# A change to a kernel

A Trainium2 kernel in raw Bass. Each change is traced through the code before it is run; then its result is given, and at the end why.

## The inputs

From the reference program:

~~~python
kernel_name = 'mk_dlrm_tower_d1_rec_r8_a99a77'
~~~

The reference program's inputs, by name, type and shape:

~~~text
dense_ctx: float32 [2048, 16]
ids: int32 [2048, 32]
tbl_0: float32 [125000, 64]
tbl_1: float32 [1000, 64]
tbl_2: float32 [1000, 64]
tbl_3: float32 [1000, 64]
tbl_4: float32 [12500, 64]
tbl_5: float32 [1250, 64]
tbl_6: float32 [12500, 64]
tbl_7: float32 [1250, 64]
tbl_8: float32 [1250, 64]
tbl_9: float32 [1000, 64]
tbl_10: float32 [1000, 64]
tbl_11: float32 [125000, 64]
tbl_12: float32 [12500, 64]
tbl_13: float32 [125000, 64]
tbl_14: float32 [12500, 64]
tbl_15: float32 [1000, 64]
tbl_16: float32 [1000, 64]
tbl_17: float32 [12500, 64]
tbl_18: float32 [12500, 64]
tbl_19: float32 [12500, 64]
tbl_20: float32 [1250, 64]
tbl_21: float32 [12500, 64]
tbl_22: float32 [1000, 64]
tbl_23: float32 [1000, 64]
tbl_24: float32 [1250, 64]
tbl_25: float32 [1000, 64]
tbl_26: float32 [1000, 64]
tbl_27: float32 [1000, 64]
tbl_28: float32 [1250, 64]
tbl_29: float32 [1250, 64]
tbl_30: float32 [1250, 64]
tbl_31: float32 [1000, 64]
W_top1: float32 [512, 512]
b_top1: float32 [512]
W_top2: float32 [512, 256]
b_top2: float32 [256]
W_top3: float32 [256, 1]
L0_rec_w: float32 [496, 64, 64]
~~~

## The kernel

This version passes the check below. Lines that stand in the diff are not repeated here, as marked.

~~~python
from contextlib import ExitStack
import concourse.bass as bass
from concourse import mybir
# ... lines 4 to 112 stand in the diff
    LOW, UP = slice(0, EMBED), slice(EMBED, P)
    with ExitStack() as stack:
        def sb(name, shape, dt=F32):
            return stack.enter_context(nc.sbuf_tensor(name, shape, dt))
        def sem(name):
            return stack.enter_context(nc.semaphore(name))
        const_sb = sb("const_sb", [P, const.shape[1]])
# ... lines 120 to 145 stand in the diff
        gathered = [sem(f"gathered{s}") for s in range(G_SLOTS)]
# ... lines 147 to 152 stand in the diff
        reduced = sem("reduced")
        z_out = sem("z_out")
# ... lines 155 to 169 stand in the diff
            pool.nop(nofuse=True)
            def gather(n, k):
                t, m = n // DUOS, DUOS - 1 - n % DUOS
# ... lines 173 to 398 stand in the diff
    from concourse.bass_utils import run_bass_kernel_spmd
    nc = bacc.Bacc("TRN2", target_bir_lowering=False, num_devices=1)
    a = {k: np.asarray(v) for k, v in inputs.items()}
    const = np.zeros((P, P + 122), np.float32)
    const[:, :P] = np.eye(P, dtype=np.float32)
    const[:EMBED, P + 30] = 1
    const[EMBED:, P + 31] = 1
# ... lines 406 to 432 stand in the diff
        "b2": a["b_top2"].reshape(HID2 // P, P).T,
        "ctx": a["dense_ctx"].T,
    }
    for f in range(FIELDS):
        arrays[f"tbl_{f}"] = a[f"tbl_{f}"]
    arrays = {f"in_{k}": np.ascontiguousarray(v) for k, v in arrays.items()}
    ap = {k: nc.dram_tensor(k, v.shape, mybir.dt.from_np(v.dtype), kind="ExternalInput").ap()
          for k, v in arrays.items()}
    out = nc.dram_tensor("out_y", (1, BATCH), mybir.dt.float32, kind="ExternalOutput").ap()
    dlrm_tower(nc, ap["in_const"], ap["in_ids"], ap["in_w"], ap["in_w1"], ap["in_w2"], ap["in_w3"], ap["in_b1"],
               ap["in_b2"], ap["in_ctx"], [ap[f"in_tbl_{f}"] for f in range(FIELDS)], out)
    r = run_bass_kernel_spmd(nc, [arrays], core_ids=[0])
    return r.results[0]["out_y"].reshape(BATCH, 1)
~~~

## The check

Each version is built for the chip and then run in the instruction-level simulator with its race detector on. The run must end, and the outputs must be finite and agree with the reference within bounds. A version can fail by a data race, a semaphore race, a deadlock, NaN or inf, wrong values, a read of memory that it has not written, or a refusal by the build. The simulator fills memory that was never written with NaN and refuses most reads of bytes that still belong to an earlier tile.

## Change 1, to the kernel above

~~~diff
--- before.py
+++ after.py
@@ -4,109 +4,168 @@
 BATCH, FIELDS, EMBED, CTX = 2048, 32, 64, 16
 HID1, HID2 = 512, 256
 P = 128
-TILE = 512
-TILES = BATCH // TILE
-SUBS = TILE // P
+FULL, HALF = 512, 256
+WIDTHS = (HALF, FULL, FULL, FULL, HALF)
+TILES = len(WIDTHS)
+FIRST_COL = [sum(WIDTHS[:t]) for t in range(TILES)]
 DUOS, QUADS = FIELDS // 2, FIELDS // 4
-HALF, BLOCK = EMBED // 2, 32
+PART, BLOCK = EMBED // 2, 32
 PAIRS = FIELDS * (FIELDS - 1) // 2
 KTILES = 4
 MLP_STEPS = HID1 // P + HID2 // P + 1
-GATHERS = 16 * 2 * SUBS
-def ahead(n):
-    return 2 if n < 10 else 3 if n < DUOS else G_SLOTS
 def pair_index(i, j):
+    i, j = min(i, j), max(i, j)
     return i * (FIELDS - 1) - i * (i - 1) // 2 + j - i - 1
-def order_pieces():
-    pieces = []
-    for m in range(DUOS - 1, 1, -1):
-        if m % 2 == 0:
-            pieces.append(("duo", m, m + 1))
-        pieces += [("low", m, q) for q in range(QUADS - 1, m // 2, -1)]
-    pieces.insert(len(pieces) - 2, ("duo", 0, 1))
-    return pieces + [("low", m, q) for q in range(QUADS - 1, 0, -1) for m in (1, 0)]
-SECOND = {"duo": "twin", "low": "high"}
-PIECES = order_pieces()
-ROUND = 4
-ROUNDS = 2 * len(PIECES) // ROUND
-UNITS = []
-for _r in range(ROUNDS):
-    _two = PIECES[2 * _r:2 * _r + 2]
-    UNITS += _two + [(SECOND[_k], _a, _b) for _k, _a, _b in _two]
-NUNIT = len(UNITS)
-def duos_of(u):
-    kind, m, q = UNITS[u]
-    return (m, q) if kind in ("duo", "twin") else (m, 2 * q, 2 * q + 1)
-def moved_of(u):
-    kind, m, q = UNITS[u]
-    return (m, q) if kind in ("duo", "twin") else (m,)
-FIRST_OF_DUO = [min(u for u in range(NUNIT) if m in duos_of(u)) for m in range(DUOS)]
-FINAL_OF_DUO = [max(u for u in range(NUNIT) if m in moved_of(u)) for m in range(DUOS)]
-FIRST_OF_QUAD = [min((u for u, (k, _, q) in enumerate(UNITS) if k == "low" and q == Q), default=-1) for Q in range(QUADS)]
-FINAL_OF_QUAD = [max((u for u, (k, _, q) in enumerate(UNITS) if k == "high" and q == Q), default=-1) for Q in range(QUADS)]
-ROUNDS_KT = ROUNDS // KTILES
+def order_groups():
+    low = []
+    for m in range(13, 1, -1):
+        low += [(m, q) for q in range(QUADS - 1, m // 2, -1)]
+    low += [(m, q) for q in range(QUADS - 1, 0, -1) for m in (1, 0)]
+    groups = [("low", low[k:k + 2]) for k in range(0, len(low), 2)]
+    for at, q in ((2, 7), (7, 5), (18, 3), (29, 1)):
+        groups.insert(at, ("star", (q, q - 1)))
+    return groups
+GROUPS = order_groups()
+NGROUP = len(GROUPS)
+SLOTS4 = 4
+def star_units(qa, qb):
+    a, b = [4 * qa + k for k in range(4)], [4 * qb + k for k in range(4)]
+    return [((a[2], (a[0], a[1])), (a[1], (a[0], a[3]))),
+            ((b[0], (b[2], b[3])), (b[1], (b[0], b[3]))),
+            ((b[2], (b[1], b[3])), (a[3], (a[0], a[2])))]
+def rounds_of(t):
+    return NGROUP if WIDTHS[t] == FULL else NGROUP // 2
+def groups_of(t, r):
+    return (r,) if WIDTHS[t] == FULL else (2 * r, 2 * r + 1)
+def steps_of(t, r):
+    if WIDTHS[t] == FULL:
+        return [(r, (p,)) for p in range(4 if GROUPS[r][0] == "low" else 3)]
+    return [(g, (j, j + 2) if GROUPS[g][0] == "low" or j == 0 else (j,)) for g in (2 * r, 2 * r + 1) for j in range(2)]
+ROUND0 = [sum(rounds_of(k) for k in range(t)) for t in range(TILES + 1)]
+ROUNDS = [(t, r) for t in range(TILES) for r in range(rounds_of(t))]
+STEP0 = [0]
+for _t, _r in ROUNDS:
+    STEP0.append(STEP0[-1] + len(steps_of(_t, _r)))
+STEPS = [(g, k) for g, (t, r) in enumerate(ROUNDS) for k in range(len(steps_of(t, r)))]
+ROUNDS_KT = 8
+Z_TILES = [rounds_of(t) // ROUNDS_KT for t in range(TILES)]
+Z0 = [sum(Z_TILES[:t]) for t in range(TILES + 1)]
+def sources(g, p):
+    kind, what = GROUPS[g]
+    if kind == "low":
+        return (what[p % 2][0],)
+    return tuple(side[0] // 2 for side in star_units(*what)[p])
+def duos_needed(g, p):
+    kind, what = GROUPS[g]
+    if kind == "low":
+        m, q = what[p % 2]
+        return (m, 2 * q, 2 * q + 1)
+    return tuple({f // 2 for s, fs in star_units(*what)[p] for f in (s, *fs)})
+def quad_of(g, p):
+    return GROUPS[g][1][p % 2][1] if GROUPS[g][0] == "low" else None
+def tile_steps(t):
+    return [(STEP0[ROUND0[t] + r] + k, g, ps) for r in range(rounds_of(t)) for k, (g, ps) in enumerate(steps_of(t, r))]
+FIRST_DUO = [[min(n for n, g, ps in tile_steps(t) if any(m in duos_needed(g, p) for p in ps)) for m in range(DUOS)] for t in range(TILES)]
+FIRST_SOURCE = [[min(n for n, g, ps in tile_steps(t) if any(m in sources(g, p) for p in ps)) for m in range(DUOS)] for t in range(TILES)]
+FINAL_DUO = [[max(n for n, g, ps in tile_steps(t) for p in ps if m in (sources(g, p) if GROUPS[g][0] == "low" else duos_needed(g, p)))
+              for m in range(DUOS)] for t in range(TILES)]
+FIRST_QUAD = [[min((n for n, g, ps in tile_steps(t) if any(quad_of(g, p) == q for p in ps)), default=-1) for q in range(QUADS)] for t in range(TILES)]
+FINAL_QUAD = [[max((n for n, g, ps in tile_steps(t) if any(quad_of(g, p) == q for p in ps)), default=-1) for q in range(QUADS)] for t in range(TILES)]
+STAR_GROUP = {what[0]: g for g, (kind, what) in enumerate(GROUPS) if kind == "star"}
+FINAL_STAR = [{q: max(n for n, g, ps in tile_steps(t) if g == STAR_GROUP[q]) for q in STAR_GROUP} for t in range(TILES)]
 W_SLOTS, W_PART = 64, 8
 W_PARTS = W_SLOTS // W_PART
+PARTS_TILE = NGROUP * SLOTS4 // W_PART
 MAIN = 3
-P_SLOTS = 16
+P_ROUNDS = 4
 PAST = 3
-LAG = 4
-E_SLOTS = 8
+E_SLOTS, MIX_SLOTS = 8, 4
 Q_SLOTS = 8
 G_SLOTS = 6
-FULL = [r for r in range(ROUNDS) if all(PIECES[2 * r + h][0] == "low" for h in range(2))]
-FOLDS = [(t, r) for t in range(TILES) for r in FULL if (t == TILES - 1 or r not in (9, 17, 25, 29)) and (t < TILES - 1 or r < ROUNDS - 3)]
-POOL_GATHERS = 4
-def z_row(u, x, n):
-    r, p = divmod(u, ROUND)
-    kt, rr = divmod(r, ROUNDS_KT)
-    return kt * P + 32 * (2 * (p % 2) + x) + 4 * rr + n + (2 if UNITS[u][0] == "twin" else 0)
-def w1_rows():
-    rows, ctx = [0] * (KTILES * P), 0
-    for u, (kind, m, q) in enumerate(UNITS):
-        for x in range(2):
-            for n in range(4 if kind in ("low", "high") else 2):
-                if kind == "twin" and n == x:
-                    rows[z_row(u, x, n)] = PAIRS + ctx
+def foldable(t, r):
+    return all(GROUPS[g][0] == "low" for g in groups_of(t, r))
+UNFOLDED = {0: range(16), 1: range(20), 2: (6, 14, 22, 28), 3: (6, 14, 22, 28), 4: range(13, 16)}
+FOLDS = [(t, r) for t, r in ROUNDS if foldable(t, r) and r not in UNFOLDED[t]]
+def z_place(t, g):
+    if WIDTHS[t] == FULL:
+        return g // ROUNDS_KT, g % ROUNDS_KT, g // ROUNDS_KT
+    k, rr = divmod(g // 2, ROUNDS_KT)
+    return k, rr, 2 * k + g % 2
+def z_row(rr, p, x, n, star):
+    return 32 * (2 * (p % 2) + x) + 4 * rr + n + (2 if star and p >= 2 else 0)
+def w1_rows(t):
+    rows = [0] * (KTILES * P)
+    ctx = 0
+    for g, (kind, what) in enumerate(GROUPS):
+        _, rr, kt = z_place(t, g)
+        if kind == "low":
+            for p, (m, q) in enumerate(what):
+                for x in range(2):
+                    for n in range(4):
+                        rows[kt * P + z_row(rr, p, x, n, False)] = pair_index(2 * m + x, 4 * q + n)
+        else:
+            for p, unit in enumerate(star_units(*what)):
+                for x, (s, fs) in enumerate(unit):
+                    for n, f in enumerate(fs):
+                        rows[kt * P + z_row(rr, p, x, n, True)] = pair_index(s, f)
+            for x in range(2):
+                for n in range(2):
+                    rows[kt * P + z_row(rr, 3, x, n, True)] = PAIRS + ctx
                     ctx += 1
-                elif kind == "twin":
-                    k = q if x == 0 else m
-                    rows[z_row(u, x, n)] = pair_index(2 * k, 2 * k + 1)
-                else:
-                    rows[z_row(u, x, n)] = pair_index(2 * m + x, 2 * q + n if kind == "duo" else 4 * q + n)
     return rows
-W1_ROWS = w1_rows()
-CTX_ROWS = [[(z % P, W1_ROWS[z] - PAIRS) for z in range(kt * P, kt * P + P) if W1_ROWS[z] >= PAIRS] for kt in range(KTILES)]
-DUO_ROUNDS = (-9, -7, -5, -3, -1, 1, 3, 5, 7, 9, 11, 13, 15, 17, 19, 21)
-MLP_ROUNDS = (6, 10, 14, 18, 22, 26, 30)
+STARS = [g for g in range(NGROUP) if GROUPS[g][0] == "star"]
+STEADY = (-6, -4, -3, -1, 0, 2, 3, 4, 7, 9, 11, 13, 15, 18, 20, 22)
+DUO_AT = {1: (-4, -2, -1, 0, 0, 2, 3, 4, 7, 9, 11, 13, 16, 18, 20, 22), 2: STEADY, 3: STEADY, 4: (-8, -7, -6, -5, -4, -3, -2, -1, 0, 2, 3, 4, 6, 7, 8, 9)}
+MLP_AT = {1: (5, 9, 13, 17, 21, 25, 29), 2: (5, 9, 13, 17, 21, 25, 29), 3: (5, 9, 13, 17, 21, 25, 29), 4: (4, 5, 6, 8, 10, 11, 12)}
 def order_events():
     due = {}
+    def put(n, event):
+        due.setdefault(n, []).append(event)
     for t in range(TILES):
-        for j, r in enumerate(DUO_ROUNDS):
+        at = {}
+        for j in range(DUOS):
             m = DUOS - 1 - j
-            at = t * NUNIT + ROUND * r if t else min(FIRST_OF_DUO[m] - (j > 6), ROUND * (r + 1) if j > 12 else NUNIT)
-            due.setdefault(at, []).append(("duo", t, m))
+            n = max(FIRST_DUO[t][m] - 1, 0) if t == 0 else min(STEP0[ROUND0[t] + DUO_AT[t][j]], FIRST_DUO[t][m])
+            at[m] = max(n, at.get(m + 1, 0))
+            put(at[m], ("duo", t, m))
+        for q in range(QUADS - 1, -1, -1):
+            g = STAR_GROUP[q if q % 2 else q + 1]
+            star = g if WIDTHS[t] == FULL else g // 2
+            lead = (2 if WIDTHS[t] == FULL else 0) + q % 2
+            put(max(STEP0[max(ROUND0[t] + star - lead, 0)], at[2 * q]), ("mix", t, q))
         if t:
-            for n, r in enumerate(MLP_ROUNDS):
-                due.setdefault(t * NUNIT + ROUND * r, []).append(("mlp", t - 1, n))
+            for n, r in enumerate(MLP_AT[t]):
+                put(STEP0[ROUND0[t] + r], ("mlp", t - 1, n))
     ev = []
-    for t in range(TILES):
-        for u in range(NUNIT):
-            ev += due.get(t * NUNIT + u, [])
-            ev.append(("unit", t, u))
-            if u % ROUND == LAG - 1:
-                r = t * ROUNDS + u // ROUND - PAST
-                if r >= 0:
-                    ev.append(("reduce", r // ROUNDS, r % ROUNDS))
-                    if r % ROUNDS_KT == ROUNDS_KT - 1:
-                        ev.append(("z", r // ROUNDS, r % ROUNDS // ROUNDS_KT))
-    ev += [("reduce", TILES - 1, ROUNDS - k) for k in range(PAST, 0, -1)] + [("z", TILES - 1, KTILES - 1)]
+    for G, (t, r) in enumerate(ROUNDS):
+        for k in range(len(steps_of(t, r))):
+            ev += due.get(STEP0[G] + k, [])
+            ev.append(("step", G, k))
+        ev.append(("end", G, 0))
+        if G >= PAST:
+            ev.append(("reduce", G - PAST, 0))
+            pt, pr = ROUNDS[G - PAST]
+            if pr % ROUNDS_KT == ROUNDS_KT - 1:
+                ev.append(("z", pt, pr // ROUNDS_KT))
+    ev += [("reduce", len(ROUNDS) - k, 0) for k in range(PAST, 0, -1)] + [("z", TILES - 1, Z_TILES[-1] - 1)]
     return ev + [("mlp", TILES - 1, n) for n in range(MLP_STEPS)]
 EVENTS = order_events()
-EVICTED = {}
+EVICTED, MIXED = {}, {}
 for _e in EVENTS:
     if _e[0] in ("duo", "mlp"):
         EVICTED[_e] = len(EVICTED) + 1
+    elif _e[0] == "mix":
+        MIXED[_e] = len(MIXED) + 1
+def duo_number(t, m):
+    return DUOS * t + DUOS - 1 - m
+def gathers(t):
+    return 2 * WIDTHS[t] // P
+GATHERED = {}
+_count = [0] * G_SLOTS
+for _n in range(TILES * DUOS):
+    _count[_n % G_SLOTS] += 16 * gathers(_n // DUOS)
+    GATHERED[_n] = _count[_n % G_SLOTS]
+FREE_ROUNDS, FREE_GATHERS = 36, 188
 def dlrm_tower(nc, const, ids, wsrc, w1, w2, w3, b1, b2, ctx_t, tables, out):
     F32, I32 = mybir.dt.float32, mybir.dt.int32
     ALU, ACT = mybir.AluOpType, mybir.ActivationFunctionType
@@ -120,26 +179,26 @@
         ident = const_sb[:, 0:P]
         sel_duo = const_sb[:, P:P + 62]
         sel_quad = const_sb[:, P + 62:P + 122]
-        idx = sb("idx", [P, TILES, FIELDS * SUBS], I32)
-        emb = sb("emb", [P, G_SLOTS, SUBS, P])
-        e_t = sb("e_t", [P, E_SLOTS, TILE])
-        quad_t = sb("quad_t", [P, Q_SLOTS, 2, TILE])
+        idx = sb("idx", [P, BATCH // P, FIELDS], I32)
+        emb = sb("emb", [P, G_SLOTS, FULL // P, P])
+        e_t = sb("e_t", [P, E_SLOTS + MIX_SLOTS, FULL])
+        quad_t = sb("quad_t", [P, Q_SLOTS, 2, FULL])
         w_sb = sb("w_sb", [P, W_SLOTS, P])
-        prod = sb("prod", [P, 2 * P_SLOTS, TILE])
-        y_sb = sb("y_sb", [1, TILE])
-        z_sb = sb("z_sb", [P, 2, KTILES, TILE])
-        h1 = sb("h1", [P, HID1 // P, TILE])
-        h2 = sb("h2", [P, HID2 // P, TILE])
+        prod = sb("prod", [P, 8 * P_ROUNDS, FULL])
+        z_sb = sb("z_sb", [P, 2, KTILES, FULL])
+        h1 = sb("h1", [P, HID1 // P, FULL])
+        h2 = sb("h2", [P, HID2 // P, FULL])
         w1_sb = sb("w1_sb", [P, KTILES, HID1])
         w2_sb = sb("w2_sb", [P, HID1 // P, HID2])
         w3_sb = sb("w3_sb", [P, HID2 // P])
         b1_sb = sb("b1_sb", [P, HID1 // P])
         b2_sb = sb("b2_sb", [P, HID2 // P])
-        main_ps = stack.enter_context(nc.psum_tensor("main_ps", [P, 2 * MAIN, TILE], F32))
-        z_ps = stack.enter_context(nc.psum_tensor("z_ps", [P, TILE], F32))
-        x_ps = stack.enter_context(nc.psum_tensor("x_ps", [P, TILE], F32))
+        main_ps = stack.enter_context(nc.psum_tensor("main_ps", [P, 2 * MAIN, FULL], F32))
+        z_ps = stack.enter_context(nc.psum_tensor("z_ps", [P, FULL], F32))
+        x_ps = stack.enter_context(nc.psum_tensor("x_ps", [P, FULL], F32))
         const_in = sem("const_in")
         mlp_in = sem("mlp_in")
+        w1_in = sem("w1_in")
         ctx_in = sem("ctx_in")
         idx_in = [sem("idx_first"), sem("idx_rest")]
         w_in = [sem(f"w_in{k}") for k in range(W_PARTS)]
@@ -147,6 +206,7 @@
         transposed = sem("transposed")
         kept = sem("kept")
         evicted = sem("evicted")
+        mixed = sem("mixed")
         mains = sem("mains")
         products = sem("products")
         dma_folded = [sem(f"dma_folded{k}") for k in range(4)]
@@ -155,15 +215,31 @@
         mlp_ps = sem("mlp_ps")
         y_out = sem("y_out")
         block = stack.enter_context(nc.Block())
-        def duo_number(t, m):
-            return DUOS * t + DUOS - 1 - m
-        def e_duo(t, m, n=1):
-            s = duo_number(t, m) % E_SLOTS
-            return e_t[:, s:s + n, :]
+        def e_place(t, m):
+            j = DUOS - 1 - m
+            return (j % E_SLOTS, 0) if WIDTHS[t] == FULL else (j // 2, HALF * (j % 2))
+        def e_duo(t, m):
+            s, c = e_place(t, m)
+            return e_t[:, s, c:c + WIDTHS[t]]
+        def mix(t, k):
+            return e_t[:, E_SLOTS + k, 0:WIDTHS[t]]
+        def two_of_e(t, first, second):
+            (s0, c0), (s1, c1) = first, second
+            flat = e_t[:, :, :].rearrange("p s n -> p (s n)")
+            a, b = s0 * FULL + c0, s1 * FULL + c1
+            return bass.AP(e_t, a, [list(flat.ap[0]), [b - a, 2], [1, WIDTHS[t]]])
+        def star_operand(t, qa, qb, p):
+            if p == 0:
+                return two_of_e(t, e_place(t, 2 * qa), (E_SLOTS, 0))
+            if p == 1:
+                return two_of_e(t, e_place(t, 2 * qb + 1), (E_SLOTS + 1, 0))
+            return two_of_e(t, (E_SLOTS + 2, 0), (E_SLOTS + 3, 0))
         def quad_slot(t, q):
             return ((QUADS - 1) * t + QUADS - 1 - q) % Q_SLOTS
         def mlp_bank(t, n):
-            return main_ps[:, n, :] if t == TILES - 1 and n < 2 * MAIN else x_ps[:, :]
+            return main_ps[:, n, 0:WIDTHS[t]] if t == TILES - 1 and n < 2 * MAIN else x_ps[:, 0:WIDTHS[t]]
+        def prod_tile(G, p, x):
+            return 8 * (G % P_ROUNDS) + 2 * p + x
         @block.gpsimd
         def _(pool):
             pool.wait_ge(idx_in[0], 16)
@@ -173,226 +249,302 @@
                 if n == DUOS and k == 0:
                     pool.wait_ge(idx_in[1], 16)
                     pool.nop(nofuse=True)
-                if n >= ahead(n) and k == 0:
-                    pool.wait_ge(transposed, n - ahead(n) + 1)
+                if n >= G_SLOTS and k == 0:
+                    pool.wait_ge(transposed, n - G_SLOTS + 1)
                     pool.nop(nofuse=True)
-                odd, s = divmod(k, SUBS)
-                f = 2 * m + odd
+                odd, s = divmod(k, WIDTHS[t] // P)
+                f, row = 2 * m + odd, FIRST_COL[t] // P + s
                 pool.indirect_dma_start(
                     out=emb[:, n % G_SLOTS, s, odd * EMBED:(odd + 1) * EMBED], out_offset=None,
-                    in_=tables[f], in_offset=bass.IndirectOffsetOnAxis(
-                        ap=idx[:, t, f * SUBS + s:f * SUBS + s + 1], axis=0),
+                    in_=tables[f], in_offset=bass.IndirectOffsetOnAxis(ap=idx[:, row, f:f + 1], axis=0),
                 ).then_inc(gathered[n % G_SLOTS], 16)
-            def fold(t, r):
-                n = FOLDS.index((t, r))
-                s = 2 * ((NUNIT * t + ROUND * r) % P_SLOTS)
-                pool.wait_ge(products, NUNIT * t + ROUND * (r + 1))
+            def fold(G):
+                n = FOLDS.index(ROUNDS[G])
+                s = prod_tile(G, 0, 0)
+                pool.wait_ge(products, STEP0[G + 1])
                 pool.nop(nofuse=True)
                 pool.dma_start(prod[:, s:s + 4, :].rearrange("p a n -> p (a n)"), prod[:, s + 4:s + 8, :].rearrange("p a n -> p (a n)"),
                                accum_op=ALU.add).then_inc(dma_folded[n % 4], 16)
-            todo = [(n, k) for n in range(TILES * DUOS) for k in range(2 * SUBS)]
-            seen = 0
-            for kind, t, n in EVENTS:
+            todo = [(n, k) for n in range(TILES * DUOS) for k in range(gathers(n // DUOS))]
+            total, seen = len(todo), 0
+            for kind, a, b in EVENTS:
                 if kind == "duo":
-                    seen = duo_number(t, n) + 1
-                elif kind == "unit" and n % ROUND == ROUND - 1:
-                    paced = t > 0 or n > 10 * ROUND
-                    room = len([g for g in todo if g[0] < seen + ahead(g[0])])
-                    for _ in range(min(room, POOL_GATHERS) if paced else room):
+                    while todo and todo[0][0] <= duo_number(a, b):
                         gather(*todo.pop(0))
-                    if (t, n // ROUND) in FOLDS:
-                        fold(t, n // ROUND)
-                    elif paced:
-                        pool.wait_ge(products, NUNIT * t + n + 1)
-                        pool.nop(nofuse=True)
+                    seen = duo_number(a, b) + 1
+                elif kind == "end":
+                    goal = total if a < FREE_ROUNDS else min(total, FREE_GATHERS + 4 * (a + 1 - FREE_ROUNDS))
+                    while total - len(todo) < goal and todo[0][0] < seen + G_SLOTS:
+                        gather(*todo.pop(0))
+                    if ROUNDS[a] in FOLDS:
+                        fold(a)
             for s in range(G_SLOTS):
-                pool.wait_ge(gathered[s], GATHERS * (TILES * DUOS // G_SLOTS))
+                pool.wait_ge(gathered[s], max(GATHERED[n] for n in range(TILES * DUOS) if n % G_SLOTS == s))
         @block.sync
         def _(sp):
-            sp.dma_start(idx[:, 0, :], ids[:, 0, :]).then_inc(idx_in[0], 16)
+            rows0 = WIDTHS[0] // P
+            sp.dma_start(idx[:, 0:rows0, :], ids[:, 0:rows0, :]).then_inc(idx_in[0], 16)
             sp.dma_start(const_sb[:, :], const).then_inc(const_in, 16)
             def load_weights(n):
                 if n >= W_PARTS:
-                    sp.wait_ge(mains, W_PART * (n - W_PARTS + 1))
-                a, s = W_PART * n % NUNIT, W_PART * (n % W_PARTS)
+                    t, k = divmod(n - W_PARTS, PARTS_TILE)
+                    last = ROUND0[t] + (2 * k + 1 if WIDTHS[t] == FULL else k)
+                    sp.wait_ge(mains, STEP0[last + 1])
+                a, s = W_PART * (n % PARTS_TILE), W_PART * (n % W_PARTS)
                 sp.dma_start(w_sb[:, s:s + W_PART, :], wsrc[:, a:a + W_PART, :]).then_inc(w_in[n % W_PARTS], 16)
             load_weights(0)
-            sp.wait_ge(gathered[0], GATHERS)
+            sp.wait_ge(gathered[0], GATHERED[0])
             for n in range(1, W_PARTS):
                 load_weights(n)
-            sp.dma_start(idx[:, 1:, :], ids[:, 1:, :]).then_inc(idx_in[1], 16)
-            for dst, src in ((w1_sb, w1), (w2_sb, w2)):
-                sp.dma_start(dst[:, :, :], src).then_inc(mlp_in, 16)
+            sp.dma_start(idx[:, rows0:, :], ids[:, rows0:, :]).then_inc(idx_in[1], 16)
+            def load_w1(t):
+                sp.dma_start(w1_sb[:, :, :], w1[int(WIDTHS[t] == FULL)]).then_inc(w1_in, 16)
+            load_w1(0)
+            sp.dma_start(w2_sb[:, :, :], w2).then_inc(mlp_in, 16)
             for dst, src in ((w3_sb, w3), (b1_sb, b1), (b2_sb, b2)):
                 sp.dma_start(dst[:, :], src).then_inc(mlp_in, 16)
-            for kind, t, n in EVENTS:
-                if kind == "unit" and n % W_PART == W_PART - 1 and NUNIT * t + n + W_SLOTS < NUNIT * TILES:
-                    load_weights((NUNIT * t + n) // W_PART + W_PARTS)
+            for kind, a, b in EVENTS:
+                if kind == "end":
+                    t, r = ROUNDS[a]
+                    done, each = (r + 1, 2) if WIDTHS[t] == FULL else (r + 1, 1)
+                    n = PARTS_TILE * t + done // each - 1 + W_PARTS
+                    if done % each == 0 and n < PARTS_TILE * TILES:
+                        load_weights(n)
                 elif kind == "z":
-                    if CTX_ROWS[n]:
-                        sp.wait_ge(z_out, KTILES * t + n + 1)
-                    for row, f in CTX_ROWS[n]:
-                        sp.dma_start(z_sb[row:row + 1, t % 2, n, :], ctx_t[f:f + 1, t * TILE:(t + 1) * TILE]).then_inc(ctx_in, 16)
-                elif kind == "mlp" and n == MLP_STEPS - 1:
-                    sp.wait_ge(evicted, EVICTED["mlp", t, n])
-                    sp.dma_start(out[:, t * TILE:(t + 1) * TILE], y_sb[:, :]).then_inc(y_out, 16)
+                    for i, g in enumerate(STARS):
+                        k, rr, _ = z_place(a, g)
+                        if k != b:
+                            continue
+                        sp.wait_ge(z_out, Z0[a] + k + 1)
+                        c = 0 if WIDTHS[a] == FULL else HALF * (g % 2)
+                        for x in range(2):
+                            row, f = z_row(rr, 3, x, 0, True), 4 * i + 2 * x
+                            sp.dma_start(z_sb[row:row + 2, a % 2, k, c:c + WIDTHS[a]],
+                                         ctx_t[f:f + 2, FIRST_COL[a]:FIRST_COL[a] + WIDTHS[a]]).then_inc(ctx_in, 16)
+                elif kind == "mlp":
+                    if b == HID1 // P and a + 1 < TILES and WIDTHS[a + 1] != WIDTHS[a]:
+                        sp.wait_ge(mlp_ps, MLP_STEPS * a + HID1 // P)
+                        load_w1(a + 1)
+                    if b == MLP_STEPS - 1:
+                        sp.wait_ge(evicted, EVICTED["mlp", a, b])
+                        sp.dma_start(out[:, FIRST_COL[a]:FIRST_COL[a] + WIDTHS[a]], h1[0:1, 0, 0:WIDTHS[a]]).then_inc(y_out, 16)
             sp.wait_ge(y_out, 16 * TILES)
         @block.tensor
         def _(pe):
             def transpose_duo(t, m):
                 n = duo_number(t, m)
-                pe.wait_ge(gathered[n % G_SLOTS], GATHERS * (n // G_SLOTS + 1))
+                pe.wait_ge(gathered[n % G_SLOTS], GATHERED[n])
                 before = EVICTED["duo", t, m] - 1
                 if before:
                     pe.wait_ge(evicted, before)
-                for s in range(SUBS):
+                for s in range(WIDTHS[t] // P):
                     last = nc.tensor.transpose(x_ps[:, s * P:(s + 1) * P], emb[:, n % G_SLOTS, s, :], ident)
                 last.then_inc(transposed, 1)
-            def main_products(t, u):
-                kind, m, q = UNITS[u]
-                for d in range(DUOS):
-                    if FIRST_OF_DUO[d] == u:
+            def main_products(G, k):
+                t, r = ROUNDS[G]
+                n = STEP0[G] + k
+                g, ps = steps_of(t, r)[k]
+                for d in range(DUOS - 1, -1, -1):
+                    if FIRST_SOURCE[t][d] == n:
                         if d > 1:
                             pe.wait_ge(kept, (DUOS - 2) * t + DUOS - d)
                         else:
                             pe.wait_ge(evicted, EVICTED["duo", t, d])
-                if u % W_PART == 0:
-                    n = (NUNIT * t + u) // W_PART
-                    pe.wait_ge(w_in[n % W_PARTS], 16 * (n // W_PARTS + 1))
-                done = NUNIT * t + u - MAIN + 1
-                if done > 0:
-                    pe.wait_ge(products, done)
-                slot = 2 * ((NUNIT * t + u) % MAIN)
-                even, odd = (e_duo(t, m + 1), e_duo(t, m)) if kind == "twin" else (e_duo(t, m), e_duo(t, m))
-                nc.tensor.matmul(main_ps[:, slot, :], w_sb[LOW, u % W_SLOTS, :], even[LOW, 0, :], start=True, stop=True)
-                nc.tensor.matmul(main_ps[:, slot + 1, :], w_sb[UP, u % W_SLOTS, :], odd[UP, 0, :], start=True, stop=True)\
-                  .then_inc(mains, 1)
-            def reduce_round(t, r):
-                kt = r // ROUNDS_KT
-                if r % ROUNDS_KT == 0 and KTILES * t + kt > 0:
-                    pe.wait_ge(z_out, KTILES * t + kt)
-                pe.wait_ge(products, NUNIT * t + ROUND * (r + 1))
-                whole = (t, r) not in FOLDS
-                if not whole:
+                if g % 2 == 0 and ps[0] == 0:
+                    part = PARTS_TILE * t + g // 2
+                    pe.wait_ge(w_in[part % W_PARTS], 16 * (part // W_PARTS + 1))
+                if n >= MAIN:
+                    pe.wait_ge(products, n - MAIN + 1)
+                slot = 2 * (n % MAIN)
+                for h, p in enumerate(ps):
+                    kind, what = GROUPS[g]
+                    u = (NGROUP * SLOTS4 * t + SLOTS4 * g + p) % W_SLOTS
+                    if kind == "low":
+                        low = up = what[p % 2][0]
+                    else:
+                        low, up = (side[0] // 2 for side in star_units(*what)[p])
+                    c = slice(HALF * h, HALF * h + WIDTHS[t])
+                    nc.tensor.matmul(main_ps[:, slot, c], w_sb[LOW, u, :], e_duo(t, low)[LOW, :], start=True, stop=True)
+                    last = nc.tensor.matmul(main_ps[:, slot + 1, c], w_sb[UP, u, :], e_duo(t, up)[UP, :], start=True, stop=True)
+                last.then_inc(mains, 1)
+            def reduce_round(G):
+                t, r = ROUNDS[G]
+                k, rr = divmod(r, ROUNDS_KT)
+                if rr == 0 and Z0[t] + k > 0:
+                    pe.wait_ge(z_out, Z0[t] + k)
+                pe.wait_ge(products, STEP0[G + 1])
+                folded = (t, r) in FOLDS
+                if folded:
                     n = FOLDS.index((t, r))
                     pe.wait_ge(dma_folded[n % 4], 16 * (n // 4 + 1))
-                rr = r % ROUNDS_KT
-                for p in range(ROUND if whole else 2):
-                    kind, slot = UNITS[ROUND * r + p][0], 2 * ((NUNIT * t + ROUND * r + p) % P_SLOTS)
-                    for x in range(2):
-                        g = 2 * (p % 2) + x
-                        if kind in ("low", "high"):
-                            lhs = sel_quad[:, 28 - 4 * rr:60 - 4 * rr]
-                        else:
-                            s = 2 * rr + (kind == "twin")
-                            lhs = sel_duo[:, 30 - 2 * s:62 - 2 * s]
-                        last = nc.tensor.matmul(z_ps[32 * g:32 * g + 32, :], lhs, prod[:, slot + x, :], start=(rr == 0 and p < 2),
-                                                stop=(rr == ROUNDS_KT - 1 and p >= 2 * whole))
+                kinds = [GROUPS[g][0] for g in groups_of(t, r)]
+                if len(set(kinds)) == 1:
+                    spans = [(kinds[0], slice(0, FULL))]
+                else:
+                    spans = [(kind, slice(HALF * c, HALF * c + HALF)) for c, kind in enumerate(kinds)]
+                todo = []
+                for p in range(2 if folded else 4):
+                    for kind, c in spans:
+                        if kind == "low" or p < 3:
+                            todo += [(p, x, kind, c) for x in range(2)]
+                for i, (p, x, kind, c) in enumerate(todo):
+                    q = 2 * (p % 2) + x
+                    if kind == "low":
+                        lhs = sel_quad[:, 28 - 4 * rr:60 - 4 * rr]
+                    else:
+                        s = 2 * rr + (p >= 2)
+                        lhs = sel_duo[:, 30 - 2 * s:62 - 2 * s]
+                    final = not any(2 * (pp % 2) + xx == q for pp, xx, _, _ in todo[i + 1:])
+                    last = nc.tensor.matmul(z_ps[32 * q:32 * q + 32, c], lhs, prod[:, prod_tile(G, p, x), c],
+                                            start=(rr == 0 and p < 2), stop=(rr == ROUNDS_KT - 1 and final))
                 last.then_inc(reduced, 1)
             def mlp(t, n):
                 bank = mlp_bank(t, n)
+                width = WIDTHS[t]
                 if t == 0 and n == 0:
-                    pe.wait_ge(mlp_in, 5 * 16)
+                    pe.wait_ge(mlp_in, 4 * 16)
                 if n == 0:
-                    pe.wait_ge(ctx_in, 16 * CTX * (t + 1))
+                    pe.wait_ge(w1_in, 16 * (1 + sum(WIDTHS[k + 1] != WIDTHS[k] for k in range(t))))
+                    pe.wait_ge(ctx_in, 16 * 2 * len(STARS) * (t + 1))
                 pe.wait_ge(evicted, EVICTED["mlp", t, 0] - 1 if t == TILES - 1 and n else EVICTED["mlp", t, n] - 1)
                 if t == TILES - 1:
-                    pe.wait_ge(products, NUNIT * TILES)
-                if n < HID1 // P:
-                    w, x, m = w1_sb, z_sb[:, t % 2], n
-                elif n < MLP_STEPS - 1:
-                    w, x, m = w2_sb, h1, n - HID1 // P
-                else:
-                    w, x, m = w3_sb, h2, 0
-                depth = HID2 // P if x is h2 else KTILES
+                    pe.wait_ge(products, STEP0[-1])
+                depth = HID2 // P if n == MLP_STEPS - 1 else KTILES
                 for k in range(depth):
-                    if n == 0 and k in (0, KTILES - 1):
-                        pe.wait_ge(z_out, KTILES * (t + 1) - (k == 0))
-                    if n == HID1 // P:
-                        pe.wait_ge(evicted, EVICTED["mlp", t, k])
-                    if x is h2:
+                    if n < HID1 // P:
+                        if n == 0 and k == 0:
+                            pe.wait_ge(z_out, Z0[t + 1])
+                        if width == FULL:
+                            rhs = z_sb[:, t % 2, k, :]
+                        else:
+                            rhs = z_sb[:, t % 2, k // 2, HALF * (k % 2):HALF * (k % 2) + HALF]
+                        lhs, dst = w1_sb[:, k, n * P:(n + 1) * P], bank
+                    elif n < MLP_STEPS - 1:
+                        m = n - HID1 // P
+                        if m == 0:
+                            pe.wait_ge(evicted, EVICTED["mlp", t, k])
+                        lhs, rhs, dst = w2_sb[:, k, m * P:(m + 1) * P], h1[:, k, 0:width], bank
+                    else:
                         pe.wait_ge(evicted, EVICTED["mlp", t, HID1 // P + k])
-                        lhs, dst = w3_sb[:, k:k + 1], bank[0:1, :]
-                    else:
-                        lhs, dst = w[:, k, m * P:(m + 1) * P], bank[:, :]
-                    last = nc.tensor.matmul(dst, lhs, x[:, k, :], start=(k == 0), stop=(k == depth - 1))
+                        lhs, rhs, dst = w3_sb[:, k:k + 1], h2[:, k, 0:width], bank[0:1, :]
+                    last = nc.tensor.matmul(dst, lhs, rhs, start=(k == 0), stop=(k == depth - 1))
                 last.then_inc(mlp_ps, 1)
             pe.wait_ge(const_in, 16)
-            for kind, t, n in EVENTS:
+            for kind, a, b in EVENTS:
                 if kind == "duo":
-                    transpose_duo(t, n)
-                elif kind == "unit":
-                    main_products(t, n)
+                    transpose_duo(a, b)
+                elif kind == "step":
+                    main_products(a, b)
                 elif kind == "reduce":
-                    reduce_round(t, n)
+                    reduce_round(a)
                 elif kind == "mlp":
-                    mlp(t, n)
+                    mlp(a, b)
         @block.vector
         def _(dve):
-            for t in range(TILES):
-                for u, (kind, m, q) in enumerate(UNITS):
-                    n = NUNIT * t + u
-                    dve.wait_ge(mains, n + 1)
-                    if n >= P_SLOTS:
-                        dve.wait_ge(reduced, (n - P_SLOTS) // ROUND + 1)
-                    if kind == "twin":
-                        e_q = e_duo(t, q, 2)
-                    elif kind == "duo":
-                        e_q = e_duo(t, q).to_broadcast([P, 2, TILE])
-                    else:
-                        h = int(kind == "high")
-                        if FIRST_OF_QUAD[q] == u:
-                            dve.wait_ge(evicted, EVICTED["duo", t, 2 * q])
-                        e_q = quad_t[:, quad_slot(t, q), h:h + 1, :].to_broadcast([P, 2, TILE])
-                    slot, s = 2 * (n % MAIN), 2 * (n % P_SLOTS)
-                    nc.vector.tensor_tensor(prod[:, s:s + 2, :], main_ps[:, slot:slot + 2, :], e_q, ALU.mult)\
-                      .then_inc(products, 1)
+            for n, (G, k) in enumerate(STEPS):
+                t, r = ROUNDS[G]
+                g, ps = steps_of(t, r)[k]
+                kind, what = GROUPS[g]
+                dve.wait_ge(mains, n + 1)
+                if k == 0 and G >= P_ROUNDS:
+                    dve.wait_ge(reduced, G - P_ROUNDS + 1)
+                slot, j = 2 * (n % MAIN), ps[0] % 2
+                if kind == "star":
+                    if ps[0] == 0:
+                        dve.wait_ge(mixed, MIXED["mix", t, what[1]])
+                    for h, p in enumerate(ps):
+                        c = slice(HALF * (g % 2), HALF * (g % 2) + HALF) if WIDTHS[t] == HALF else slice(0, FULL)
+                        a = prod_tile(G, p, 0)
+                        ins = nc.vector.tensor_tensor(prod[:, a:a + 2, c], main_ps[:, slot:slot + 2, HALF * h:HALF * h + WIDTHS[t]],
+                                                      star_operand(t, *what, p), ALU.mult)
+                elif WIDTHS[t] == FULL:
+                    m, q = what[j]
+                    if FIRST_QUAD[t][q] == n:
+                        dve.wait_ge(evicted, EVICTED["duo", t, 2 * q])
+                    h, a = ps[0] // 2, prod_tile(G, ps[0], 0)
+                    ins = nc.vector.tensor_tensor(prod[:, a:a + 2, :], main_ps[:, slot:slot + 2, :],
+                                                  quad_t[:, quad_slot(t, q), h:h + 1, :].to_broadcast([P, 2, FULL]), ALU.mult)
+                else:
+                    m, q = what[j]
+                    if FIRST_QUAD[t][q] == n:
+                        dve.wait_ge(evicted, EVICTED["duo", t, 2 * q])
+                    s, c = prod_tile(G, 0, 0), HALF * (g % 2)
+                    to = prod[:, s:s + 8, c:c + HALF].rearrange("p (h j x) n -> p j x h n", h=2, j=2)[:, j, :, :, :]
+                    e_q = quad_t[:, quad_slot(t, q), :, 0:HALF].unsqueeze(1).to_broadcast([P, 2, 2, HALF])
+                    ins = nc.vector.tensor_tensor(to, main_ps[:, slot:slot + 2, :].rearrange("p x (h n) -> p x h n", h=2), e_q, ALU.mult)
+                ins.then_inc(products, 1)
         @block.scalar
         def _(act):
             def keep_duo(t, m):
+                width = WIDTHS[t]
                 act.wait_ge(transposed, duo_number(t, m) + 1)
-                past = duo_number(t, m) - E_SLOTS
-                if past >= 0:
-                    act.wait_ge(products, NUNIT * (past // DUOS) + FINAL_OF_DUO[DUOS - 1 - past % DUOS] + 1)
-                last = nc.scalar.activation(e_duo(t, m)[:, 0, :], x_ps[:, :], ACT.Copy)
+                j = DUOS - 1 - m
+                if width == FULL and j >= E_SLOTS:
+                    act.wait_ge(products, FINAL_DUO[t][m + E_SLOTS] + 1)
+                elif t:
+                    slot = e_place(t, m)[0]
+                    before = (slot + E_SLOTS,) if WIDTHS[t - 1] == FULL else (2 * slot, 2 * slot + 1)
+                    act.wait_ge(products, max(FINAL_DUO[t - 1][DUOS - 1 - b] for b in before) + 1)
+                last = nc.scalar.activation(e_duo(t, m), x_ps[:, 0:width], ACT.Copy)
                 q = m // 2
                 if q > 0:
                     last.then_inc(kept, 1)
                     gone, r = divmod((QUADS - 1) * t + QUADS - 1 - q - Q_SLOTS, QUADS - 1)
                     if gone >= 0 and m % 2:
-                        act.wait_ge(products, NUNIT * gone + FINAL_OF_QUAD[QUADS - 1 - r] + 1)
+                        act.wait_ge(products, FINAL_QUAD[gone][QUADS - 1 - r] + 1)
                     for h in range(2):
                         for x in range(2):
-                            rows, to = EMBED * x + HALF * h, EMBED * (m % 2) + BLOCK * x
-                            last = nc.scalar.activation(quad_t[to:to + BLOCK, quad_slot(t, q), h, :], x_ps[rows:rows + HALF, :], ACT.Copy)
+                            rows, to = EMBED * x + PART * h, EMBED * (m % 2) + BLOCK * x
+                            last = nc.scalar.activation(quad_t[to:to + BLOCK, quad_slot(t, q), h, 0:width], x_ps[rows:rows + PART, 0:width], ACT.Copy)
                 last.then_inc(evicted, 1)
-            def z_tile(t, kt):
-                act.wait_ge(reduced, ROUNDS * t + ROUNDS_KT * (kt + 1))
-                if kt == 0 and t > 1:
+            def mix_quad(t, q):
+                first, pair = q % 2 == 1, q if q % 2 else q + 1
+                act.wait_ge(evicted, EVICTED["duo", t, 2 * q])
+                if pair < QUADS - 1:
+                    act.wait_ge(products, FINAL_STAR[t][pair + 2] + 1)
+                elif t:
+                    act.wait_ge(products, FINAL_STAR[t - 1][1] + 1)
+                a, b = e_duo(t, 2 * q), e_duo(t, 2 * q + 1)
+                one, other = (mix(t, 0), mix(t, 3)) if first else (mix(t, 1), mix(t, 2))
+                nc.scalar.activation(one[LOW, :], a[LOW, :], ACT.Copy)
+                nc.scalar.activation(one[UP, :], b[UP, :], ACT.Copy)
+                if first:
+                    nc.scalar.activation(other[LOW, :], a[LOW, :], ACT.Copy)
+                    last = nc.scalar.activation(other[UP, :], b[LOW, :], ACT.Copy)
+                else:
+                    nc.scalar.activation(other[LOW, :], a[UP, :], ACT.Copy)
+                    last = nc.scalar.activation(other[UP, :], b[UP, :], ACT.Copy)
+                last.then_inc(mixed, 1)
+            def z_tile(t, k):
+                act.wait_ge(reduced, ROUND0[t] + ROUNDS_KT * (k + 1))
+                if k == 0 and t > 1:
                     act.wait_ge(mlp_ps, MLP_STEPS * (t - 2) + HID1 // P)
-                nc.scalar.activation(z_sb[:, t % 2, kt, :], z_ps[:, :], ACT.Copy).then_inc(z_out, 1)
+                nc.scalar.activation(z_sb[:, t % 2, k, :], z_ps[:, :], ACT.Copy).then_inc(z_out, 1)
             def mlp(t, n):
+                width = WIDTHS[t]
                 if t == 0 and n == 0:
-                    act.wait_ge(mlp_in, 5 * 16)
+                    act.wait_ge(mlp_in, 4 * 16)
+                if t > 0 and n == 0:
+                    act.wait_ge(y_out, 16 * t)
                 act.wait_ge(mlp_ps, MLP_STEPS * t + n + 1)
                 bank = mlp_bank(t, n)
                 if n < HID1 // P:
-                    ins = nc.scalar.activation(h1[:, n, :], bank[:, :], ACT.Relu, bias=b1_sb[:, n:n + 1])
+                    ins = nc.scalar.activation(h1[:, n, 0:width], bank, ACT.Relu, bias=b1_sb[:, n:n + 1])
                 elif n < MLP_STEPS - 1:
                     m = n - HID1 // P
-                    ins = nc.scalar.activation(h2[:, m, :], bank[:, :], ACT.Relu, bias=b2_sb[:, m:m + 1])
+                    ins = nc.scalar.activation(h2[:, m, 0:width], bank, ACT.Relu, bias=b2_sb[:, m:m + 1])
                 else:
-                    if t > 0:
-                        act.wait_ge(y_out, 16 * t)
-                    ins = nc.scalar.activation(y_sb[:, :], bank[0:1, :], ACT.Copy)
+                    ins = nc.scalar.activation(h1[0:1, 0, 0:width], bank[0:1, :], ACT.Copy)
                 ins.then_inc(evicted, 1)
-            for kind, t, n in EVENTS:
+            for kind, a, b in EVENTS:
                 if kind == "duo":
-                    keep_duo(t, n)
+                    keep_duo(a, b)
+                elif kind == "mix":
+                    mix_quad(a, b)
                 elif kind == "z":
-                    z_tile(t, n)
+                    z_tile(a, b)
                 elif kind == "mlp":
-                    mlp(t, n)
+                    mlp(a, b)
 def kernel(**inputs):
     import numpy as np
     import concourse.bacc as bacc
@@ -406,27 +558,28 @@
     for n in range(4):
         const[BLOCK * n:BLOCK * n + BLOCK, P + 62 + 28 + n] = 1
     pair = a["L0_rec_w"]
-    w = np.zeros((P, NUNIT, P), np.float32)
-    for u, (kind, m, q) in enumerate(UNITS):
-        for x in range(2):
-            rows = slice(EMBED * x, EMBED * x + EMBED)
-            if kind == "duo":
-                for n in range(2):
-                    w[rows, u, EMBED * n:EMBED * n + EMBED] = pair[pair_index(2 * m + x, 2 * q + n)]
-            elif kind == "twin":
-                if x == 0:
-                    w[rows, u, EMBED:] = pair[pair_index(2 * q, 2 * q + 1)]
-                else:
-                    w[rows, u, :EMBED] = pair[pair_index(2 * m, 2 * m + 1)].T
-            else:
-                h = HALF * (kind == "high")
-                for n in range(4):
-                    w[rows, u, BLOCK * n:BLOCK * n + BLOCK] = pair[pair_index(2 * m + x, 4 * q + n)][:, h:h + HALF]
+    def between(s, f):
+        return pair[pair_index(s, f)] if s < f else pair[pair_index(s, f)].T
+    w = np.zeros((P, NGROUP * SLOTS4, P), np.float32)
+    for g, (kind, what) in enumerate(GROUPS):
+        if kind == "low":
+            for p in range(4):
+                (m, q), h = what[p % 2], PART * (p // 2)
+                for x in range(2):
+                    for n in range(4):
+                        w[EMBED * x:EMBED * x + EMBED, SLOTS4 * g + p, BLOCK * n:BLOCK * n + BLOCK] = between(2 * m + x, 4 * q + n)[:, h:h + PART]
+        else:
+            for p, unit in enumerate(star_units(*what)):
+                for x, (s, fs) in enumerate(unit):
+                    for n, f in enumerate(fs):
+                        w[EMBED * x:EMBED * x + EMBED, SLOTS4 * g + p, EMBED * n:EMBED * n + EMBED] = between(s, f)
+    w1 = np.stack([a["W_top1"][w1_rows(WIDTHS.index(width)) if width in WIDTHS else slice(None)].reshape(KTILES, P, HID1).transpose(1, 0, 2)
+                   for width in (HALF, FULL)])
     arrays = {
         "const": const,
-        "ids": a["ids"].reshape(TILES, SUBS, P, FIELDS).transpose(2, 0, 3, 1).reshape(P, TILES, FIELDS * SUBS),
+        "ids": a["ids"].reshape(BATCH // P, P, FIELDS).transpose(1, 0, 2),
         "w": w,
-        "w1": a["W_top1"][W1_ROWS].reshape(KTILES, P, HID1).transpose(1, 0, 2),
+        "w1": w1,
         "w2": a["W_top2"].reshape(HID1 // P, P, HID2).transpose(1, 0, 2),
         "w3": a["W_top3"].reshape(HID2 // P, P).T,
         "b1": a["b_top1"].reshape(HID1 // P, P).T,
~~~

### Trace

1. Hunks in order.
   - Constants: tiles of widths 256, 512, 512, 512, 256; 32 groups (28 low, 4 star); new event tables.
   - Allocations: `e_t` has 12 slots, `prod` 32, `y_sb` is gone, and semaphores `mixed` and `w1_in` are new.
   - Pool: gather pacing and folds by round.
   - SP: weight parts, `w1` reloads, two-row ctx DMAs, output from `h1`.
   - PE: steps with one or two column halves, `z_ps` spans.
   - DVE: star and half-width products.
   - ACT: `mix_quad`, `keep_duo` waits, output into `h1`.
   - Host: weights, ids and two `w1` layouts.

2. Coverage of pairs. Low entries are 2*(1+2+3+4+5+6)=42 plus 14, giving 56, or 28 groups and 448 pairs. Each `star_units` lists all six pairs of both quads, so four stars give 48. The total is 496 = 32*31/2. Context takes 4*4=16 rows. This closes.

3. Do the star operands match? p=0 wants (a0,a1) and (a0,a3): duo 2qa, then mix 0, written `a[LOW]`, `b[UP]`. p=1 wants (b2,b3) and (b0,b3): duo 2qb+1 and mix 1. p=2 wants (b1,b3) and (a0,a2): mix 2 from `a[UP]`,`b[UP]`, mix 3 from `a[LOW]`,`b[LOW]`. Source halves also fit: a2, b0, b2 are even (LOW), and a1, b1, a3 are odd (UP). Transposed weights come from `between`.

4. SBUF bytes per partition: const 1000, idx 2048, emb 12288, e_t 24576, quad_t 32768, w_sb 32768, prod 65536, z_sb 16384, h1 8192, h2 4096, w1 8192, w2 4096, small ones 32. The sum is 211976. The Trainium skill gives 224 less 16 KiB, that is about 208 KiB. It fits by about 800 bytes, and padding four small tensors to 32 bytes stays inside. PSUM is 6+1+1=8 banks.

5. Event order. Star groups sit at 2, 7, 18, 29. First duo needs fall in order: 15,14,13 at g0, 12 at g0, 11 g1, 10 g3, 9 g4, 8 g5, 7 g8, 6 g10, 5 g12, 4 g14, 3 g17, 2 g21, 1 and 0 g24. So the `max` with `at[m+1]` never pushes a duo past its first use. At the first tile border, duo (0,0) is due at `STEP0[12]` and duo (1,15) at `STEP0[16-4]`, the same step. The outer loop puts t=0 first, so duo numbers stay in order. Tile 3's last is round 22, tile 4's first round 24.

6. `e_t` reuse. Full tile, m=7 takes duo 15's slot after `FINAL_DUO`, which counts star g2. Tile 1 slot j waits for tile 0 duos 15-2j and 14-2j; j=4 needs star 18 (half round 9) and is due at tile 1 round 0. Tile 4, j=0 to 7, slots 0 to 3, needs duos 7 to 4 of tile 3, final g18, against events at rounds 24 and later. j=8 needs duo 3, g29, at round 0 of tile 4. No cycle.

7. Mix slots. Full: pair 5 mixes at round 4, after star g2; tile 2 pair 7 mixes at round 31 of tile 1, after g29. Half: pair 5 at round 2 after star round 1; tile 1 pair 7 is due at max(-1,-2), round 15, after star round 14. `mix_quad` waits `evicted` for its own input copies, and DVE waits `mixed` of the even quad, which follows the odd one. Later writers of the sources wait the star's products, hence the mix too.

8. `quad_t`: tile 1 q=6 replaces tile 0 q=7, final g24 (half round 12), with its event at -1. Tile 4 q=6 replaces tile 3 q=7, g24, event at round 26. Both follow.

9. `prod` and folds. DVE at G≥4 waits `reduced` G-3, and round G's reduce waits its fold. Folds n and n+4 lie at least four rounds apart, so `dma_folded[n%4]` has one DMA in flight. A half-width low step writes tiles 4h+2j+x with p=j+2h, as `prod_tile` does. Its operands have three free dimensions each, with one PSUM input. Star p=3 stays unwritten, and the reduce reads `p < 3` only, in that column span.

10. Can a second `start` in one bank wipe `z_ps` bits? The Trainium skill says first_mm clears a whole bank on the quadrants written. Split spans occur at half rounds 1, 3, 9, 14, where rr is 1, 3, 1, 6. Starts occur at rr=0, rounds 0 and 8 (groups 0,1 and 16,17, all low), with one 512-wide span. Thus no split start. In full tiles, g7 is a star with rr=7; `final` closes each quadrant. In half-width steps the main products put up to two starts in separate columns of a bank but never accumulate; data survives.

11. Weights: `load_weights(8)` reuses part 0, waits mains of half round 0. For full tiles it waits round 2k+1. PE waits at `g % 2 == 0 and ps[0] == 0`, and SP issues in matching order; 8 parts of lead avoid a stall. `w1_in` wants 16, 32, 32, 32, 48; SP reloads after a=0 and a=3, after the four hidden-1 matmul groups. `mlp_in` has four DMAs, 64.

12. ctx: 8 DMAs per tile, wait 128(t+1). Tile t+1's first come after its z at round 10, whose ACT copy follows mlp(t,0) at round 4 or 5, so the count cannot be met early. Rows 32*(2+x)+4rr+2 and next match `w1_rows`; half columns follow `g % 2` and PE's `k % 2`.

13. Gathers: n+6 waits `transposed` n+1, itself behind the full `GATHERED` value. Row starts are 0, 2, 6, 10, 14; idx rest is waited at n=16. The total is 512, and the `while` stops on an empty list since goal ≤ total.

14. Output in `h1[0:1, 0]`: written after mlp_ps for step 6, when steps 4 and 5 have read `h1`. The next tile's n=0 waits `y_out` 16t, whose DMA SP issues at an earlier event. This holds for the last tile as well.

15. No fault is found. The riskiest new accesses are the mix slots with the hand-built two-block read, closed by `dve.wait_ge(mixed, ...)` and `FINAL_STAR`. Remaining doubt lies in SBUF's margin of about 800 bytes and builder acceptance of the new patterns. The forecast is a pass.

Verdict before the run: it passes the check (chance of passing: 80 in 100).

### Result

The version passed the check. It also gave the right result on a Trainium2 chip.

## Why change 1 passed

A near version deadlocked:

~~~text
DeadlockException: Deadlock detected!
simulate(): machine quiescent with 5 timeline(s) still parked — deadlock:
  Core 0: PE waits for PL, PL waits for DVE, DVE waits for PE.
  Core 0: PE is stuck at I-3119 (EventSemaphore, just before kernel.py:340): gathered3 (Sem117) is 352 and must be >= 448. PL I-567 (DMACopy, kernel.py:258) would add 16, but comes 3 instructions after I-563, where PL is stuck; 61 more instructions would add to it.
[cut]
~~~

From that version to this one:

~~~diff
--- before.py
+++ after.py
@@ -85,5 +85,5 @@
 def foldable(t, r):
     return all(GROUPS[g][0] == "low" for g in groups_of(t, r))
-UNFOLDED = {0: range(16), 1: range(14), 2: (6, 14, 22, 28), 3: (6, 14, 22, 28), 4: range(13, 16)}
+UNFOLDED = {0: range(16), 1: range(20), 2: (6, 14, 22, 28), 3: (6, 14, 22, 28), 4: range(13, 16)}
 FOLDS = [(t, r) for t, r in ROUNDS if foldable(t, r) and r not in UNFOLDED[t]]
 def z_place(t, g):
@@ -115,7 +115,6 @@
     return rows
 STARS = [g for g in range(NGROUP) if GROUPS[g][0] == "star"]
-DUO_AT = {1: (-4, -2, -1, 0, 0, 2, 3, 4, 7, 9, 11, 13, 15, 17, 19, 21), 2: (-8, -6, -4, -2, 0, 2, 3, 4, 6, 8, 10, 12, 14, 16, 18, 20),
-          3: (-8, -6, -4, -2, 0, 2, 3, 4, 6, 8, 10, 12, 14, 16, 18, 20), 4: (-8, -7, -6, -5, -4, -3, -2, -1, 0, 2, 3, 4, 6, 7, 8, 9)}
-MIX_LEAD = 3
+STEADY = (-6, -4, -3, -1, 0, 2, 3, 4, 7, 9, 11, 13, 15, 18, 20, 22)
+DUO_AT = {1: (-4, -2, -1, 0, 0, 2, 3, 4, 7, 9, 11, 13, 16, 18, 20, 22), 2: STEADY, 3: STEADY, 4: (-8, -7, -6, -5, -4, -3, -2, -1, 0, 2, 3, 4, 6, 7, 8, 9)}
 MLP_AT = {1: (5, 9, 13, 17, 21, 25, 29), 2: (5, 9, 13, 17, 21, 25, 29), 3: (5, 9, 13, 17, 21, 25, 29), 4: (4, 5, 6, 8, 10, 11, 12)}
 def order_events():
@@ -167,5 +166,5 @@
     _count[_n % G_SLOTS] += 16 * gathers(_n // DUOS)
     GATHERED[_n] = _count[_n % G_SLOTS]
-LEAD_GATHERS = 30
+FREE_ROUNDS, FREE_GATHERS = 36, 188
 def dlrm_tower(nc, const, ids, wsrc, w1, w2, w3, b1, b2, ctx_t, tables, out):
     F32, I32 = mybir.dt.float32, mybir.dt.int32
@@ -271,7 +270,9 @@
             for kind, a, b in EVENTS:
                 if kind == "duo":
+                    while todo and todo[0][0] <= duo_number(a, b):
+                        gather(*todo.pop(0))
                     seen = duo_number(a, b) + 1
                 elif kind == "end":
-                    goal = min(total, LEAD_GATHERS + 4 * (a + 1))
+                    goal = total if a < FREE_ROUNDS else min(total, FREE_GATHERS + 4 * (a + 1 - FREE_ROUNDS))
                     while total - len(todo) < goal and todo[0][0] < seen + G_SLOTS:
                         gather(*todo.pop(0))
~~~

The easiest place to break is Pool's order of gathers and folds. `fold(G)` holds Pool at `pool.wait_ge(products, STEP0[G + 1])`, so every gather needed for those products must already be issued. The new loop `while todo and todo[0][0] <= duo_number(a, b)` ensures this, because each duo event comes before the steps that use it.

The near version issued gathers only to `LEAD_GATHERS + 4 * (a + 1)`. Its message has `gathered3` at 352, with 448 needed. Slot 3 totals 192 after tile 0 and 320 after duo 21, so 448 is duo 27, tile 1 duo 4, with two of eight gathers done. That is 64 + 88 + 2 = 154 gathers, which equals 30 + 4*31, the goal at the end of round 30.

Round 30 is tile 1 round 14, the first fold under `1: range(14)`. Duo 27 is transposed before round 29. So PE waits for the gathers, Pool (likely the wait of that fold) for products, and DVE for PE, as in the printed cycle.

This version also has `1: range(20)`, so its first fold is round 36, and it has no count limit before then. Either guard without the other: not run. The rule comes from the code, and the message confirms the cycle.

The trace in hindsight. The forecast was right. Step 13 came nearest: it linked each gather's `transposed` wait to the earlier full `GATHERED` value and recounted 512. It never asked whether a fold's `products` wait can stand in Pool's stream ahead of gathers that those products need, and it did not name the loop at the duo event that closes this. Step 9 looked at folds only for buffer reuse and the semaphore.



The result settles step 15's doubts: 211976 bytes per partition fit in the about 208 KiB, and the hand-built patterns were accepted.

To carry over. When a change paces Pool's gathers by count and interleaves them with folds that wait on products, list for each fold the gathers its products need and check that all are issued before that wait, starting with the first folded round.
